# A change to a kernel

A Trainium2 kernel in Tile for eight cores. Each change is traced through the code before it is run; then its result is given, and at the end why.

## The inputs

From the reference program:

~~~python
kernel_name = 'mk_seq_preln_d1_jaxref_r8_f33dcc'
~~~

The reference program's inputs, by name, type and shape, before any split over the cores:

~~~text
L0_attn_X: bfloat16 [1, 2048, 256]
L0_attn_ln_g: bfloat16 [256]
L0_attn_ln_b: bfloat16 [256]
L0_attn_Wq: bfloat16 [256, 256]
L0_attn_bq: bfloat16 [256]
L0_attn_Wk: bfloat16 [256, 256]
L0_attn_bk: bfloat16 [256]
L0_attn_Wv: bfloat16 [256, 256]
L0_attn_bv: bfloat16 [256]
L0_attn_Wo: bfloat16 [256, 256]
L0_attn_bo: bfloat16 [256]
L0_ffn_SU_ug: bfloat16 [256]
L0_ffn_SU_dp: bfloat16 [1024]
L0_ffn_Wscale_ug: bfloat16 [2048]
L0_ffn_Wscale_dp: bfloat16 [256]
L0_ffn_W_up: bfloat16 [1024, 256]
L0_ffn_W_gate: bfloat16 [1024, 256]
L0_ffn_W_down: bfloat16 [256, 1024]
~~~

## The kernel

This version passes the check below.

~~~python
import itertools
import numpy as np
import ml_dtypes
import concourse.bass as bass
from concourse import mybir
dt = mybir.dt
AF = mybir.ActivationFunctionType
ALU = mybir.AluOpType
AX = mybir.AxisListType
BF, F32, I32 = dt.bfloat16, dt.float32, dt.int32
G = [list(range(8))]
NEG = -1.0e9
EPS = 1e-5
MARGIN = 280.0
KEYS = 64
LMAX = 1e30
def _had(n):
    h = np.array([[1.0]], np.float32)
    while h.shape[0] < n:
        h = np.block([[h, h], [h, -h]])
    return h
def _blk(a):
    return a.reshape(2, 128, 256).transpose(1, 0, 2).reshape(128, 512)
_CW = {}
NC0 = 128 * 3 + 36
def _consts():
    p = np.arange(128)
    tri = np.where(p[:, None] > p[None, :], NEG, 0.0)
    sel = np.zeros((128, 2, 17), np.float32)
    hm = np.zeros((128, 2), np.float32)
    for h in range(2):
        hm[32 * h:32 * h + 32, h] = 1.0
        for r in range(17):
            sel[32 * h + r, h, r] = 1.0
    parts = [
        ("ident", np.eye(128)),
        ("tri", tri),
        ("maskq", np.concatenate([tri.T[:, 0:64]] * 2, 1)),
        ("sel", sel.reshape(128, 34)),
        ("hm", hm),
        ("H", _blk(_had(256) / 16.0)),
        ("Hp", _had(128)),
        ("Hn", -_had(128)),
    ]
    off = 0
    for n, a in parts:
        _CW[n] = (off, off + a.shape[1])
        off += a.shape[1]
    return np.concatenate([a for _, a in parts], 1).astype(np.float32).astype(ml_dtypes.bfloat16)
def input_shard_spec():
    ax = ("core_a", "core_b", "hbm")
    return {
        "L0_attn_Wq": (None, ax),
        "L0_attn_Wk": (None, ax),
        "L0_attn_Wv": (None, ax),
        "L0_attn_bq": (ax,),
        "L0_attn_bk": (ax,),
        "L0_attn_bv": (ax,),
        "L0_ffn_W_up": (ax, None),
        "L0_ffn_W_gate": (ax, None),
        "L0_ffn_W_down": (ax, None),
        "L0_ffn_Wscale_dp": (ax,),
    }
def kernel(tc, ins, outs):
    nc = tc.nc
    V, A, T, P, SY = nc.vector, nc.scalar, nc.tensor, nc.gpsimd, nc.sync
    I = {k.split("_", 1)[1]: v for k, v in ins.items()}
    out = outs[0]
    cdram = nc.inline_tensor(_consts(), name="consts")
    ncw = cdram.shape[1]
    eng = mybir.EngineType
    with (
        tc.tile_pool(name="sb", bufs=1) as sb,
        tc.tile_pool(name="wk", bufs=2) as wk,
        tc.tile_pool(name="pp", bufs=4) as pp,
        tc.tile_pool(name="psS", bufs=2, space=bass.MemoryType.PSUM) as psS,
        tc.tile_pool(name="psA", bufs=1, space=bass.MemoryType.PSUM) as psA,
        tc.tile_pool(name="psM", bufs=3, space=bass.MemoryType.PSUM) as psM,
    ):
        def m(shape, d, name):
            return psM.tile(shape, d, name=name, tag="m")
        def cc(n, a=None, b=None):
            o, e = _CW[n]
            return cst[:, o + (a or 0): (e if b is None else o + b)]
        def gather(dst, src):
            with tc.collective(replica_groups=G, shared_outs=[dst], sems=1) as cl:
                (r,) = cl.sems
                inc = cl.remote_dma_broadcast_einops(dst, src, remote_sem=r, repeat="R p f -> S p R f")
                cl.wait_inc(r, inc, acquire=[dst])
        pid = SY.partition_id()
        xs = sb.tile([128, 2, 256], BF, name="xs")
        xr = I["attn_X"][0].rearrange("(c r j) d -> r c j d", c=4, r=8)
        for t in range(2):
            SY.dma_start(xs[:, t, :], xr[bass.ds(pid, 1), 2 * t:2 * t + 2].rearrange("r c j d -> (r c) j d"))
        cst = sb.tile([128, ncw], BF, name="cst")
        A.dma_start(cst[:, 0:NC0], cdram[:, 0:NC0])
        wraw = sb.tile([128, 3, 2, 32], BF, name="wraw")
        for i, n in enumerate("qkv"):
            A.dma_start(wraw[:, i], I[f"attn_W{n}"].rearrange("(k p) c -> p k c", p=128))
        gb = sb.tile([128, 2, 2], BF, name="gb")
        A.dma_start(gb[:, 0, :], I["attn_ln_g"].rearrange("(k p) -> p k", p=128))
        A.dma_start(gb[:, 1, :], I["attn_ln_b"].rearrange("(k p) -> p k", p=128))
        braw = sb.tile([1, 3, 32], BF, name="braw")
        for i, n in enumerate("qkv"):
            SY.dma_start(braw[:, i, :], I[f"attn_b{n}"].rearrange("(o c) -> o c", o=1))
        SY.dma_start(cst[:, NC0:ncw], cdram[:, NC0:ncw])
        wsu = sb.tile([128, 2, 1], BF, name="wsu")
        wn = sb.tile([128, 2, 256], BF, name="wn")
        wsd = sb.tile([32, 1], BF, name="wsd")
        wd = sb.tile([32, 1024], BF, name="wd")
        su = sb.tile([128, 2], BF, name="su")
        sd = sb.tile([128, 8], BF, name="sd")
        x4 = sb.tile([64, 4, 256], BF, name="x4")
        bob = sb.tile([64, 256], BF, name="bob")
        wo = sb.tile([128, 2, 256], BF, name="wo")
        SY.dma_start(wsu[:], I["ffn_Wscale_ug"].rearrange("(g r p) -> p g r", g=2, r=8)[:, :, bass.ds(pid, 1)])
        SY.dma_start(wn[:, 0, :], I["ffn_W_up"][:, :])
        SY.dma_start(wn[:, 1, :], I["ffn_W_gate"][:, :])
        SY.dma_start(su[:], I["ffn_SU_ug"].rearrange("(k p) -> p k", p=128))
        SY.dma_start(wd[:], I["ffn_W_down"][:, :])
        SY.dma_start(wsd[:], I["ffn_Wscale_dp"].rearrange("(p o) -> p o", o=1))
        SY.dma_start(sd[:], I["ffn_SU_dp"].rearrange("(k p) -> p k", p=128))
        SY.dma_start(bob[:], I["attn_bo"].rearrange("(o d) -> o d", o=1).to_broadcast([64, 256]))
        SY.dma_start(x4[:].unsqueeze(1), xr[bass.ds(pid, 1)].rearrange("r c j d -> j r c d"))
        SY.dma_start(wo[:], I["attn_Wo"].rearrange("(k p) d -> p k d", p=128))
        wqk = sb.tile([128, 2, 2, 128], BF, name="wqk")
        brow = sb.tile([1, 2, 128], BF, name="brow")
        onesr = sb.tile([1, 128], BF, name="onesr")
        onec = sb.tile([64, 1], BF, name="onec")
        gbf = sb.tile([128, 2, 2], F32, name="gbf")
        bcol = sb.tile([128, 4], F32, name="bcol")
        hmf = sb.tile([128, 2], F32, name="hmf")
        bvb = sb.tile([128, 32], F32, name="bvb")
        nb = sb.tile([128, 2, 256], BF, name="nb")
        xnT = sb.tile([128, 2, 2, 2, 64], BF, name="xnT")
        xa = [sb.tile([128, 8, 2, 64], BF, name=f"xa{c}") for c in range(2)]
        xa23 = sb.tile([128, 8, 2, 2, 64], BF, name="xa23")
        mhalf = sb.tile([128, 1], F32, name="mhalf")
        qT = [sb.tile([128, 512], BF, name=f"qT{c}") for c in range(4)]
        kT = [sb.tile([128, 512], BF, name=f"kT{c}") for c in range(4)]
        va = [sb.tile([128, 4, 2, 32], BF, name=f"va{c}") for c in range(4)]
        cm = [sb.tile([128, 4, 128], BF, name=f"cm{c}") for c in range(4)]
        kz = sb.tile([128, 2, KEYS], BF, name="kz")
        xb = sb.tile([64, 4, 256], F32, name="xb")
        flg = sb.tile([64, 4, 16], F32, name="flg")
        acc_sb = [sb.tile([64, 512], BF, name=f"acc{c}") for c in range(4)]
        ans = [sb.tile([64, 8, 32], BF, name=f"an{c}") for c in range(4)]
        rcv = [sb.tile([64, 8, 32], BF, name=f"rcv{c}") for c in range(4)]
        flall = sb.tile([64, 8, 2], BF, name="flall")
        wall = sb.tile([128, 8, 768], BF, name="wall")
        oall = [sb.tile([64, 8, 256], BF, name=f"oall{c}") for c in range(4)]
        def tok(c, k):
            return xa[c][:, :, k, :] if c < 2 else xa23[:, :, c - 2, k, :]
        def clear(c):
            P.memset(va[c][:], 0.0)
            P.memset(va[c][:, :, :, 16:17], 1.0)
            P.memset(cm[c][:], 0.0)
        mvs = [sb.tile([128, 2], F32, name=f"mv{t}") for t in range(2)]
        rss = [sb.tile([128, 1], F32, name=f"rs{t}") for t in range(2)]
        def stats(t):
            st = wk.tile([128, 6], F32, name="st")
            V.bn_stats(st[:], xs[:, t, :])
            V.bn_aggr(mvs[t][:], st[:])
            ve = wk.tile([128, 1], F32, name="ve")
            V.tensor_scalar(ve[:], mvs[t][:, 1:2], 1.0 + EPS, EPS * EPS, ALU.mult, ALU.add)
            P.tensor_tensor(rss[t][:], ve[:], mhalf[:], ALU.pow)
        def own(t):
            V.tensor_scalar(nb[:, t, :], xs[:, t, :], mvs[t][:, 0:1], rss[t][:], ALU.subtract, ALU.mult)
            pt = m([128, 2, 2, 64], BF, "pt")
            for k in range(2):
                T.transpose(pt[:, k].rearrange("p c n -> p (c n)"), nb[:, t, 128 * k:128 * k + 128], cc("ident"))
            for k in range(2):
                V.tensor_scalar(xnT[:, t, :, k, :], pt[:, k], gbf[:, 0, k:k + 1], gbf[:, 1, k:k + 1], ALU.mult, ALU.add)
            if t == 0:
                for c in range(2):
                    gather(xa[c][:].rearrange("p R k n -> p R (k n)"), xnT[:, 0, c].rearrange("p k n -> p (k n)"))
            else:
                gather(xa23[:].rearrange("p R c k n -> p R (c k n)"), xnT[:, 1].rearrange("p c k n -> p (c k n)"))
        def biases():
            pb_ = m([128, 34], F32, "pbias")
            for i in range(2):
                T.matmul(pb_[:, i:i + 1], lhsT=brow[:, i, :], rhs=onesr[:, 0:1], start=True, stop=True)
            T.matmul(pb_[:, 2:34], lhsT=onesr[:], rhs=braw[:, 2, :], start=True, stop=True)
            V.tensor_copy(bcol[:, 0:2], pb_[:, 0:2])
            V.tensor_copy(hmf[:], cc("hm"))
            V.tensor_scalar(bcol[:, 2:4], hmf[:], pb_[:, 1:2], None, ALU.mult)
            V.tensor_copy(bvb[:], pb_[:, 2:34])
        def proj_mm(c):
            pq = m([128, 512], F32, "pq")
            for k in range(2):
                T.matmul(pq[:], lhsT=wqk[:, 0, k, :], rhs=tok(c, k), start=k == 0, stop=k == 1)
            pk = m([128, 512], F32, "pk")
            for k in range(2):
                T.matmul(pk[:], lhsT=wqk[:, 1, k, :], rhs=tok(c, k), start=k == 0, stop=k == 1)
            return pq, pk
        def proj_evac(c, ps):
            pq, pk = ps
            V.tensor_scalar(qT[c][:], pq[:], bcol[:, 0:1], None, ALU.add)
            if c == 0:
                for h in range(2):
                    A.activation(kz[:, h], pk[:, 0:KEYS], AF.Identity, bias=bcol[:, 2 + h:3 + h], scale=hmf[:, h:h + 1])
                A.activation(kT[c][:], pk[:], AF.Identity, bias=bcol[:, 1:2])
            else:
                V.tensor_scalar(kT[c][:], pk[:], bcol[:, 1:2], None, ALU.add)
        def proj_max(c):
            mx = wk.tile([128, 4, 2], F32, name="mx")
            pm = m([128, 4, 2, KEYS], F32, "pm")
            for j in range(4):
                first = c == 0 and j == 0
                T.matmul(pm[:, j], lhsT=qT[c][:, 128 * j:128 * j + 128], rhs=kz[:], start=True, stop=not first)
                if first:
                    T.matmul(pm[:, j].rearrange("p h n -> p (h n)"), lhsT=cc("ident"), rhs=cc("maskq"), start=False, stop=True)
            V.tensor_reduce(mx[:], pm[:], axis=AX.X, op=ALU.max)
            V.tensor_scalar(cm[c][:, :, 0:64].rearrange("p j (h r) -> p j h r", h=2)[:, :, :, 16], mx[:], -1.0, -MARGIN,
                            ALU.mult, ALU.add)
        def proj_shift(c):
            ps = m([128, 4, 128], F32, "ps")
            for j in range(4):
                T.matmul(ps[:, j, :], lhsT=cm[c][:, j, :], rhs=cc("ident"), start=True, stop=True)
            V.tensor_tensor(qT[c][:], ps[:].rearrange("p j n -> p (j n)"), qT[c][:], ALU.add)
        def project(c):
            ps = proj_mm(c)
            proj_evac(c, ps)
            yield
            yield
            proj_max(c)
            yield
            proj_shift(c)
            yield
            yield from values(c)
        def values(c):
            pv = m([128, 4, 32], F32, "pv")
            for j in range(4):
                for e in range(2):
                    po = pv[64 * e:64 * e + 64, j, :]
                    for k in range(2):
                        T.matmul(po, lhsT=tok(c, k)[:, 2 * j + e, :],
                                 rhs=wraw[:, 2, k, :], start=k == 0, stop=k == 1)
            V.tensor_tensor(va[c][:, :, :, 0:16], pv[:].rearrange("p j (h r) -> p j h r", h=2),
                            bvb[:].rearrange("p (h r) -> p h r", h=2).unsqueeze(1).to_broadcast([128, 4, 2, 16]), ALU.add)
            yield
        accs, Ss, prs = {}, {}, {}
        def span(c, kb):
            return max(0, 128 * (kb - 4 * c))
        def scores(c, kb):
            kc, kj, q0, diag = kb // 4, kb % 4, span(c, kb), kb >= 4 * c
            S = Ss[c, kb] = psS.tile([128, 2, 512], F32, name="S", tag="S")
            if diag:
                for h in range(2):
                    T.matmul(S[:, h, q0:q0 + 128], lhsT=cc("ident"), rhs=cc("tri"), start=True, stop=True)
                for h in range(2):
                    p = slice(32 * h, 32 * h + 32)
                    T.matmul(S[:, h, q0:q0 + 128], lhsT=kT[kc][p, 128 * kj:128 * kj + 128], rhs=qT[c][p, q0:q0 + 128],
                             start=False, stop=True, skip_group_check=True)
                q0 += 128
            if q0 < 512:
                for h in range(2):
                    p = slice(32 * h, 32 * h + 32)
                    T.matmul(S[:, h, q0:512], lhsT=kT[kc][p, 128 * kj:128 * kj + 128], rhs=qT[c][p, q0:512],
                             start=True, stop=True, skip_group_check=True)
        def exps(c, kb):
            q0 = span(c, kb)
            pr = prs[c, kb] = pp.tile([128, 2, 512], BF, name="pr")
            A.activation(pr[:, :, q0:512], Ss.pop((c, kb))[:, :, q0:512], AF.Exp, scale=0.25)
        def av(c, kb):
            kc, kj, q0, nkb = kb // 4, kb % 4, span(c, kb), 4 * c + 4
            if kb == 0:
                accs[c] = psA.tile([128, 512], F32, name="acc", tag="acc")
            pr = prs.pop((c, kb))
            for h in range(2):
                T.matmul(accs[c][32 * h:32 * h + 32, q0:512], lhsT=va[kc][:, kj, h, :], rhs=pr[:, h, q0:512],
                         start=kb == 0, stop=kb == nkb - 1, tile_position=(0, 32 * h))
            if kb == nkb - 1:
                if c < 3:
                    V.tensor_copy(acc_sb[c][:], accs[c][0:64, :])
                else:
                    V.tensor_copy(acc_sb[c][:, 0:256], accs[c][0:64, 0:256])
                    A.copy(acc_sb[c][:, 256:512], accs[c][0:64, 256:512])
        def fin(c):
            pf = m([64, 8, 2, 17], F32, "pf")
            for s in range(8):
                T.matmul(pf[:, s].rearrange("p h r -> p (h r)"), lhsT=acc_sb[c][:, 64 * s:64 * s + 64], rhs=cc("sel")[0:64],
                         start=True, stop=True)
            rl = wk.tile([64, 8, 2], F32, name="rl")
            V.reciprocal(rl[:], pf[:, :, :, 16])
            V.tensor_tensor(ans[c][:].rearrange("p s (h r) -> p s h r", h=2), pf[:, :, :, 0:16],
                            rl[:].unsqueeze(3).to_broadcast([64, 8, 2, 16]), ALU.mult)
            V.tensor_scalar(flg[:, c].rearrange("p (s h) -> p s h", s=8), pf[:, :, :, 16], LMAX, None, ALU.is_le)
            with tc.collective(replica_groups=G, shared_outs=[rcv[c][:]], sems=1) as cl:
                (r,) = cl.sems
                inc = cl.remote_dma_broadcast_einops(rcv[c][:], ans[c][:], remote_sem=r, rearrange="R p S f -> S p R f")
                cl.wait_inc(r, inc, acquire=[rcv[c][:]])
            if c == 3:
                fl = wk.tile([64, 2], BF, name="fl")
                V.tensor_reduce(fl[:, 0:1], flg[:].rearrange("p c s -> p (c s)"), axis=AX.X, op=ALU.min)
                V.tensor_copy(fl[:, 1:2], fl[:, 0:1])
                gather(flall[:], fl[:])
            yield
        def prep():
            wsuf = sb.tile([128, 2, 1], F32, name="wsuf")
            suf = sb.tile([128, 2], F32, name="suf")
            wdf = sb.tile([32, 1], F32, name="wdf")
            wsc = sb.tile([128, 2, 256], BF, name="wsc")
            wds = sb.tile([32, 1024], BF, name="wds")
            P.tensor_copy(wsuf[:], wsu[:])
            P.tensor_copy(suf[:], su[:])
            P.tensor_scalar(wdf[:], wsd[:], 1.0 / 64, 1.0, ALU.mult, ALU.mult)
            for g in range(2):
                P.tensor_scalar(wsc[:, g, :], wn[:, g, :], wsuf[:, g, :], 1.0, ALU.mult, ALU.mult)
            P.tensor_scalar(wds[:], wd[:], wdf[:], 1.0, ALU.mult, ALU.mult)
            P.tensor_tensor(xb[:], x4[:], bob[:].unsqueeze(1).to_broadcast([64, 4, 256]), ALU.add)
            mine = sb.tile([128, 768], BF, name="mine")
            yield
            pw = m([128, 2, 2, 128], BF, "pw")
            for k in range(2):
                for g in range(2):
                    T.transpose(pw[:, k, g, :], wsc[:, g, 128 * k:128 * k + 128], cc("ident"))
            wT = sb.tile([128, 2, 256], BF, name="wT")
            V.tensor_copy(wT[:], pw[:].rearrange("p k g n -> p k (g n)"))
            yield
            pd = m([128, 8, 32], BF, "pd")
            for j in range(8):
                T.transpose(pd[:, j, :], wds[:, 128 * j:128 * j + 128], cc("ident")[0:32, 0:32])
            wdt = sb.tile([128, 8, 32], BF, name="wdt")
            V.tensor_copy(wdt[:], pd[:])
            yield
            ph1 = m([128, 2, 256], F32, "ph1")
            for k in range(2):
                for j in range(2):
                    T.matmul(ph1[:, k, :], lhsT=cc("H", 256 * j + 128 * k, 256 * j + 128 * k + 128), rhs=wT[:, j, :],
                             start=j == 0, stop=j == 1)
            for k in range(2):
                V.tensor_scalar(mine[:, 256 * k:256 * k + 256], ph1[:, k, :], suf[:, k:k + 1], None, ALU.mult)
            yield
            ph = m([128, 8, 32], F32, "ph")
            h8 = _had(8)
            for i in range(8):
                for j in range(8):
                    T.matmul(ph[:, i, :], lhsT=cc("Hp" if h8[i, j] > 0 else "Hn"), rhs=wdt[:, j, :],
                             start=j == 0, stop=j == 7)
                if i % 2:
                    yield
            V.tensor_tensor(mine[:, 512:768].rearrange("p (i o) -> p i o", i=8), ph[:],
                            sd[:].unsqueeze(2).to_broadcast([128, 8, 32]), ALU.mult)
            gather(wall[:], mine[:])
        def tail(c):
            pa = m([128, 2, 64], BF, "pa")
            for k in range(2):
                T.transpose(pa[:, k, :], rcv[c][:, 4 * k:4 * k + 4, :].rearrange("p r f -> p (r f)"), cc("ident")[0:64, 0:64])
            aT = wk.tile([128, 2, 64], BF, name="aT")
            V.tensor_copy(aT[:], pa[:])
            yield
            px = m([64, 256], F32, "px")
            for k in range(2):
                T.matmul(px[:], lhsT=aT[:, k, :], rhs=wo[:, k, :], start=k == 0, stop=k == 1)
            x2 = wk.tile([64, 256], F32, name="x2")
            V.tensor_tensor(x2[:], px[:], xb[:, c, :], ALU.add)
            st = wk.tile([64, 6], F32, name="st2")
            V.bn_stats(st[:], x2[:])
            mv = wk.tile([64, 2], F32, name="mv2")
            V.bn_aggr(mv[:], st[:])
            ve = wk.tile([64, 1], F32, name="ve2")
            V.tensor_scalar(ve[:], mv[:, 1:2], EPS, None, ALU.add)
            rs = wk.tile([64, 1], F32, name="rs2")
            P.tensor_tensor(rs[:], ve[:], mhalf[0:64, :], ALU.pow)
            yield
            yield
            n = wk.tile([64, 256], BF, name="n")
            V.tensor_scalar(n[:], x2[:], mv[:, 0:1], rs[:], ALU.subtract, ALU.mult)
            yield
            pn = m([128, 2, 64], BF, "pn")
            for k in range(2):
                T.transpose(pn[:, k, :], n[:, 128 * k:128 * k + 128], cc("ident")[0:64, 0:64])
            u = wk.tile([128, 2, 64], BF, name="u")
            V.tensor_copy(u[:], pn[:])
            yield
            pg = m([128, 8, 64], F32, "pg")
            for i in range(8):
                for k in range(2):
                    T.matmul(pg[:, i, :], lhsT=wall[:, i, 256 * k + 128:256 * k + 256], rhs=u[:, k, :], start=k == 0, stop=k == 1)
            yield
            th = wk.tile([128, 8, 64], F32, name="th")
            A.activation(th[:], pg[:], AF.Tanh, scale=0.5)
            pup = m([128, 8, 64], F32, "pup")
            for i in range(8):
                for k in range(2):
                    T.matmul(pup[:, i, :], lhsT=wall[:, i, 256 * k:256 * k + 128], rhs=u[:, k, :], start=k == 0, stop=k == 1)
            z1 = wk.tile([128, 8, 64], F32, name="z1")
            V.scalar_tensor_tensor(z1[:], th[:], 1.0, pg[:], ALU.add, ALU.mult)
            yield
            z = wk.tile([128, 8, 64], BF, name="z")
            V.tensor_tensor(z[:], z1[:], pup[:], ALU.mult)
            yield
            po = m([64, 256], F32, "po")
            for i in range(8):
                T.matmul(po[:], lhsT=z[:, i, :], rhs=wall[:, :, 512 + 32 * i:544 + 32 * i], start=i == 0, stop=i == 7)
            os_ = wk.tile([64, 256], BF, name="os")
            V.tensor_tensor(os_[:], po[:], x2[:], ALU.add)
            gather(oall[c][:], os_[:])
            SY.dma_start(out[0, 512 * c:512 * c + 512].rearrange("(r j) d -> j r d", r=8), oall[c][:])
            yield
        def run(*gs):
            for _ in itertools.chain(*gs):
                pass
        warm = sb.tile([128, 512], BF, name="warm")
        def heat(n):
            if n:
                w = psA.tile([128, 512], F32, name="heat", tag="acc")
                for _ in range(n):
                    T.matmul(w[:], lhsT=warm[:, 0:128], rhs=warm[:], start=True, stop=True)
        with tc.manual_schedule(engines={eng.PE, eng.Activation, eng.DVE, eng.Pool}):
            V.memset(warm[:], 0.0)
            P.memset(mhalf[:], -0.5)
            P.memset(brow[:], 0.0)
            P.memset(brow[:, 1, 0:64].rearrange("o (g r) -> o g r", r=32)[:, :, 16:17], 1.0)
            P.memset(onesr[:], 1.0)
            P.memset(onec[:], 1.0)
            P.memset(wqk[:], 0.0)
            clear(0)
            heat(10)
            stats(0)
            for i in range(2):
                A.copy(wqk[:, i, :, 0:64].rearrange("p k (h r) -> p k h r", h=2)[:, :, :, 0:16],
                       wraw[:, i].rearrange("p k (h r) -> p k h r", h=2))
            V.tensor_copy(gbf[:], gb[:])
            own(0)
            stats(1)
            for i in range(2):
                P.tensor_copy(brow[:, i, 0:64].rearrange("o (h r) -> o h r", h=2)[:, :, 0:16],
                              braw[:, i, :].rearrange("o (h r) -> o h r", h=2))
            biases()
            own(1)
            clear(1)
            heat(3)
            a0 = proj_mm(0)
            proj_evac(0, a0)
            run(values(0))
            heat(3)
            proj_max(0)
            a1 = proj_mm(1)
            heat(2)
            proj_shift(0)
            proj_evac(1, a1)
            clear(2)
            clear(3)
            heat(2)
            steps = [(c, kb) for c in range(4) for kb in range(4 * c + 4)]
            fill = {n: [] for n in range(len(steps))}
            def put(g, *at):
                for n in at:
                    fill[n].append(g)
            def each(f, *a):
                f(*a)
                yield
            put(each(proj_max, 1), 0)
            put(each(proj_shift, 1), 1)
            put(values(1), 2)
            put(prep(), 2, 3, 4, 5, 6, 7, 8, 9, 10, 11)
            put(fin(0), 6)
            put(project(2), 5, 6, 7, 9, 10)
            put(tail(0), *range(11, 23))
            put(fin(1), 15)
            put(project(3), 16, 17, 18, 20, 21)
            put(tail(1), *range(21, 34))
            put(fin(2), 27)
            put(tail(2), *range(31, 40))
            scores(*steps[0])
            for n, (c, kb) in enumerate(steps):
                for g in fill[n]:
                    next(g, None)
                if n + 1 < len(steps):
                    scores(*steps[n + 1])
                exps(c, kb)
                if n:
                    av(*steps[n - 1])
            av(*steps[-1])
            run(*[g for n in fill for g in fill[n]], fin(3), tail(3))
~~~

## The check

Each version is built for the chip and then run in the instruction-level simulator with its race detector on. The run must end, and the outputs must be finite and agree with the reference within bounds. A version can fail by a data race, a semaphore race, a deadlock, NaN or inf, wrong values, a read of memory that it has not written, or a refusal by the build. The simulator fills memory that was never written with NaN and refuses most reads of bytes that still belong to an earlier tile. Tile gives a tile its slot at its first write; tiles of one tag take their slots in the order in which the code first writes them, while other ready work may be reordered; a deadlock over slots is found when the kernel is built.

## Change 1, to the kernel above

~~~diff
--- before.py
+++ after.py
@@ -22,25 +22,23 @@
 def _blk(a):
     return a.reshape(2, 128, 256).transpose(1, 0, 2).reshape(128, 512)
 _CW = {}
-NC0 = 128 * 3 + 36
+NC0 = 128 * 3 + 2
 def _consts():
     p = np.arange(128)
     tri = np.where(p[:, None] > p[None, :], NEG, 0.0)
-    sel = np.zeros((128, 2, 17), np.float32)
     hm = np.zeros((128, 2), np.float32)
     for h in range(2):
         hm[32 * h:32 * h + 32, h] = 1.0
-        for r in range(17):
-            sel[32 * h + r, h, r] = 1.0
+    half = np.concatenate([np.eye(128)[:, 64 * (r % 2):64 * (r % 2) + 64] for r in range(8)], 1)
     parts = [
         ("ident", np.eye(128)),
         ("tri", tri),
         ("maskq", np.concatenate([tri.T[:, 0:64]] * 2, 1)),
-        ("sel", sel.reshape(128, 34)),
         ("hm", hm),
         ("H", _blk(_had(256) / 16.0)),
         ("Hp", _had(128)),
         ("Hn", -_had(128)),
+        ("half", half),
     ]
     off = 0
     for n, a in parts:
@@ -67,7 +65,7 @@
     I = {k.split("_", 1)[1]: v for k, v in ins.items()}
     out = outs[0]
     cdram = nc.inline_tensor(_consts(), name="consts")
-    ncw = cdram.shape[1]
+    ncw = cdram.shape[1] - 512
     eng = mybir.EngineType
     with (
         tc.tile_pool(name="sb", bufs=1) as sb,
@@ -94,16 +92,27 @@
             SY.dma_start(xs[:, t, :], xr[bass.ds(pid, 1), 2 * t:2 * t + 2].rearrange("r c j d -> (r c) j d"))
         cst = sb.tile([128, ncw], BF, name="cst")
         A.dma_start(cst[:, 0:NC0], cdram[:, 0:NC0])
-        wraw = sb.tile([128, 3, 2, 32], BF, name="wraw")
-        for i, n in enumerate("qkv"):
-            A.dma_start(wraw[:, i], I[f"attn_W{n}"].rearrange("(k p) c -> p k c", p=128))
+        wqk = sb.tile([128, 2, 2, 128], BF, name="wqk")
+        brow = sb.tile([1, 2, 128], BF, name="brow")
+        V.memset(wqk[:], 0.0)
+        V.memset(brow[:], 0.0)
+        V.memset(brow[:, 1, 0:64].rearrange("o (g r) -> o g r", r=32)[:, :, 16:17], 1.0)
+        for i, n in enumerate("qk"):
+            for h in range(2):
+                A.dma_start(wqk[:, i, :, 32 * h:32 * h + 16],
+                            I[f"attn_W{n}"][:, 16 * h:16 * h + 16].rearrange("(k p) c -> p k c", p=128))
         gb = sb.tile([128, 2, 2], BF, name="gb")
         A.dma_start(gb[:, 0, :], I["attn_ln_g"].rearrange("(k p) -> p k", p=128))
         A.dma_start(gb[:, 1, :], I["attn_ln_b"].rearrange("(k p) -> p k", p=128))
-        braw = sb.tile([1, 3, 32], BF, name="braw")
-        for i, n in enumerate("qkv"):
-            SY.dma_start(braw[:, i, :], I[f"attn_b{n}"].rearrange("(o c) -> o c", o=1))
+        for i, n in enumerate("qk"):
+            SY.dma_start(brow[:, i, 0:64].rearrange("o (h r) -> o h r", h=2)[:, :, 0:16],
+                         I[f"attn_b{n}"].rearrange("(o h r) -> o h r", o=1, h=2))
+        wv = sb.tile([128, 2, 32], BF, name="wv")
+        SY.dma_start(wv[:], I["attn_Wv"].rearrange("(k p) c -> p k c", p=128))
+        bv = sb.tile([1, 32], BF, name="bv")
+        SY.dma_start(bv[:], I["attn_bv"].rearrange("(o c) -> o c", o=1))
         SY.dma_start(cst[:, NC0:ncw], cdram[:, NC0:ncw])
+        hs = sb.tile([128, 64], BF, name="hs")
         wsu = sb.tile([128, 2, 1], BF, name="wsu")
         wn = sb.tile([128, 2, 256], BF, name="wn")
         wsd = sb.tile([32, 1], BF, name="wsd")
@@ -122,11 +131,11 @@
         SY.dma_start(sd[:], I["ffn_SU_dp"].rearrange("(k p) -> p k", p=128))
         SY.dma_start(bob[:], I["attn_bo"].rearrange("(o d) -> o d", o=1).to_broadcast([64, 256]))
         SY.dma_start(x4[:].unsqueeze(1), xr[bass.ds(pid, 1)].rearrange("r c j d -> j r c d"))
+        SY.dma_start(hs[:].unsqueeze(1), cdram[:, ncw:ncw + 512].rearrange("p (r n) -> p r n", r=8)[:, bass.ds(pid, 1), :])
         SY.dma_start(wo[:], I["attn_Wo"].rearrange("(k p) d -> p k d", p=128))
-        wqk = sb.tile([128, 2, 2, 128], BF, name="wqk")
-        brow = sb.tile([1, 2, 128], BF, name="brow")
+        warm = sb.tile([128, 512], BF, name="warm")
         onesr = sb.tile([1, 128], BF, name="onesr")
-        onec = sb.tile([64, 1], BF, name="onec")
+        onec = sb.tile([128, 1], BF, name="onec")
         gbf = sb.tile([128, 2, 2], F32, name="gbf")
         bcol = sb.tile([128, 4], F32, name="bcol")
         hmf = sb.tile([128, 2], F32, name="hmf")
@@ -137,16 +146,15 @@
         xa23 = sb.tile([128, 8, 2, 2, 64], BF, name="xa23")
         mhalf = sb.tile([128, 1], F32, name="mhalf")
         qT = [sb.tile([128, 512], BF, name=f"qT{c}") for c in range(4)]
-        kT = [sb.tile([128, 512], BF, name=f"kT{c}") for c in range(4)]
+        kT = [sb.tile([128, 2, 512], BF, name=f"kT{c}") for c in range(4)]
         va = [sb.tile([128, 4, 2, 32], BF, name=f"va{c}") for c in range(4)]
         cm = [sb.tile([128, 4, 128], BF, name=f"cm{c}") for c in range(4)]
         kz = sb.tile([128, 2, KEYS], BF, name="kz")
         xb = sb.tile([64, 4, 256], F32, name="xb")
-        flg = sb.tile([64, 4, 16], F32, name="flg")
-        acc_sb = [sb.tile([64, 512], BF, name=f"acc{c}") for c in range(4)]
-        ans = [sb.tile([64, 8, 32], BF, name=f"an{c}") for c in range(4)]
-        rcv = [sb.tile([64, 8, 32], BF, name=f"rcv{c}") for c in range(4)]
-        flall = sb.tile([64, 8, 2], BF, name="flall")
+        flg = sb.tile([128, 4, 8], F32, name="flg")
+        ans = [sb.tile([128, 8, 32], BF, name=f"an{c}") for c in range(4)]
+        rcv = [sb.tile([128, 8, 32], BF, name=f"rcv{c}") for c in range(4)]
+        flall = sb.tile([128, 8, 2], BF, name="flall")
         wall = sb.tile([128, 8, 768], BF, name="wall")
         oall = [sb.tile([64, 8, 256], BF, name=f"oall{c}") for c in range(4)]
         def tok(c, k):
@@ -172,16 +180,21 @@
             for k in range(2):
                 V.tensor_scalar(xnT[:, t, :, k, :], pt[:, k], gbf[:, 0, k:k + 1], gbf[:, 1, k:k + 1], ALU.mult, ALU.add)
             if t == 0:
-                for c in range(2):
-                    gather(xa[c][:].rearrange("p R k n -> p R (k n)"), xnT[:, 0, c].rearrange("p k n -> p (k n)"))
+                with tc.collective(replica_groups=G, shared_outs=[xa[0][:], xa[1][:]], sems=2) as cl:
+                    for c in range(2):
+                        inc = cl.remote_dma_broadcast_einops(
+                            xa[c][:].rearrange("p R k n -> p R (k n)"), xnT[:, 0, c].rearrange("p k n -> p (k n)"),
+                            remote_sem=cl.sems[c], repeat="R p f -> S p R f")
+                    for c in range(2):
+                        cl.wait_inc(cl.sems[c], inc, acquire=[xa[c][:]])
             else:
                 gather(xa23[:].rearrange("p R c k n -> p R (c k n)"), xnT[:, 1].rearrange("p c k n -> p (c k n)"))
         def biases():
             pb_ = m([128, 34], F32, "pbias")
             for i in range(2):
                 T.matmul(pb_[:, i:i + 1], lhsT=brow[:, i, :], rhs=onesr[:, 0:1], start=True, stop=True)
-            T.matmul(pb_[:, 2:34], lhsT=onesr[:], rhs=braw[:, 2, :], start=True, stop=True)
-            V.tensor_copy(bcol[:, 0:2], pb_[:, 0:2])
+            T.matmul(pb_[:, 2:34], lhsT=onesr[:], rhs=bv[:], start=True, stop=True)
+            V.tensor_copy(bcol[:, 0:1], pb_[:, 0:1])
             V.tensor_copy(hmf[:], cc("hm"))
             V.tensor_scalar(bcol[:, 2:4], hmf[:], pb_[:, 1:2], None, ALU.mult)
             V.tensor_copy(bvb[:], pb_[:, 2:34])
@@ -199,9 +212,11 @@
             if c == 0:
                 for h in range(2):
                     A.activation(kz[:, h], pk[:, 0:KEYS], AF.Identity, bias=bcol[:, 2 + h:3 + h], scale=hmf[:, h:h + 1])
-                A.activation(kT[c][:], pk[:], AF.Identity, bias=bcol[:, 1:2])
-            else:
-                V.tensor_scalar(kT[c][:], pk[:], bcol[:, 1:2], None, ALU.add)
+            for h in range(2):
+                if c == 0:
+                    A.activation(kT[c][:, h], pk[:], AF.Identity, bias=bcol[:, 2 + h:3 + h], scale=hmf[:, h:h + 1])
+                else:
+                    V.tensor_scalar(kT[c][:, h], pk[:], hmf[:, h:h + 1], bcol[:, 2 + h:3 + h], ALU.mult, ALU.add)
         def proj_max(c):
             mx = wk.tile([128, 4, 2], F32, name="mx")
             pm = m([128, 4, 2, KEYS], F32, "pm")
@@ -235,7 +250,7 @@
                     po = pv[64 * e:64 * e + 64, j, :]
                     for k in range(2):
                         T.matmul(po, lhsT=tok(c, k)[:, 2 * j + e, :],
-                                 rhs=wraw[:, 2, k, :], start=k == 0, stop=k == 1)
+                                 rhs=wv[:, k, :], start=k == 0, stop=k == 1)
             V.tensor_tensor(va[c][:, :, :, 0:16], pv[:].rearrange("p j (h r) -> p j h r", h=2),
                             bvb[:].rearrange("p (h r) -> p h r", h=2).unsqueeze(1).to_broadcast([128, 4, 2, 16]), ALU.add)
             yield
@@ -245,57 +260,43 @@
         def scores(c, kb):
             kc, kj, q0, diag = kb // 4, kb % 4, span(c, kb), kb >= 4 * c
             S = Ss[c, kb] = psS.tile([128, 2, 512], F32, name="S", tag="S")
-            if diag:
-                for h in range(2):
-                    T.matmul(S[:, h, q0:q0 + 128], lhsT=cc("ident"), rhs=cc("tri"), start=True, stop=True)
-                for h in range(2):
-                    p = slice(32 * h, 32 * h + 32)
-                    T.matmul(S[:, h, q0:q0 + 128], lhsT=kT[kc][p, 128 * kj:128 * kj + 128], rhs=qT[c][p, q0:q0 + 128],
-                             start=False, stop=True, skip_group_check=True)
-                q0 += 128
-            if q0 < 512:
-                for h in range(2):
-                    p = slice(32 * h, 32 * h + 32)
-                    T.matmul(S[:, h, q0:512], lhsT=kT[kc][p, 128 * kj:128 * kj + 128], rhs=qT[c][p, q0:512],
-                             start=True, stop=True, skip_group_check=True)
+            for h in range(2):
+                T.matmul(S[:, h, q0:512], lhsT=kT[kc][:, h, 128 * kj:128 * kj + 128], rhs=qT[c][:, q0:512],
+                         start=True, stop=not diag)
+                if diag:
+                    T.matmul(S[:, h, q0:q0 + 128], lhsT=cc("ident"), rhs=cc("tri"), start=False, stop=True)
         def exps(c, kb):
             q0 = span(c, kb)
             pr = prs[c, kb] = pp.tile([128, 2, 512], BF, name="pr")
             A.activation(pr[:, :, q0:512], Ss.pop((c, kb))[:, :, q0:512], AF.Exp, scale=0.25)
         def av(c, kb):
-            kc, kj, q0, nkb = kb // 4, kb % 4, span(c, kb), 4 * c + 4
+            kc, kj = kb // 4, kb % 4
             if kb == 0:
-                accs[c] = psA.tile([128, 512], F32, name="acc", tag="acc")
+                accs[c] = psA.tile([128, 4, 2, 17], F32, name="acc", tag="acc")
+                T.matmul(accs[c][:].rearrange("p j h r -> p (j h r)"), lhsT=warm[:, 0:128], rhs=warm[:, 0:136], start=True, stop=True)
             pr = prs.pop((c, kb))
-            for h in range(2):
-                T.matmul(accs[c][32 * h:32 * h + 32, q0:512], lhsT=va[kc][:, kj, h, :], rhs=pr[:, h, q0:512],
-                         start=kb == 0, stop=kb == nkb - 1, tile_position=(0, 32 * h))
-            if kb == nkb - 1:
-                if c < 3:
-                    V.tensor_copy(acc_sb[c][:], accs[c][0:64, :])
-                else:
-                    V.tensor_copy(acc_sb[c][:, 0:256], accs[c][0:64, 0:256])
-                    A.copy(acc_sb[c][:, 256:512], accs[c][0:64, 256:512])
-        def fin(c):
-            pf = m([64, 8, 2, 17], F32, "pf")
-            for s in range(8):
-                T.matmul(pf[:, s].rearrange("p h r -> p (h r)"), lhsT=acc_sb[c][:, 64 * s:64 * s + 64], rhs=cc("sel")[0:64],
-                         start=True, stop=True)
-            rl = wk.tile([64, 8, 2], F32, name="rl")
-            V.reciprocal(rl[:], pf[:, :, :, 16])
-            V.tensor_tensor(ans[c][:].rearrange("p s (h r) -> p s h r", h=2), pf[:, :, :, 0:16],
-                            rl[:].unsqueeze(3).to_broadcast([64, 8, 2, 16]), ALU.mult)
-            V.tensor_scalar(flg[:, c].rearrange("p (s h) -> p s h", s=8), pf[:, :, :, 16], LMAX, None, ALU.is_le)
+            for j in range(max(0, kb - 4 * c), 4):
+                for h in range(2):
+                    T.matmul(accs[c][:, j, h, :], lhsT=pr[:, h, 128 * j:128 * j + 128], rhs=va[kc][:, kj, h, 0:17],
+                             start=False, stop=True, skip_group_check=True)
+            if kb == 4 * c + 3:
+                rl = wk.tile([128, 4, 2], F32, name="rl")
+                V.reciprocal(rl[:], accs[c][:, :, :, 16])
+                for e in range(2):
+                    V.tensor_tensor(ans[c][:].rearrange("p (j e) (h r) -> p j e h r", e=2, h=2)[:, :, e], accs[c][:, :, :, 0:16],
+                                    rl[:].unsqueeze(3).to_broadcast([128, 4, 2, 16]), ALU.mult)
+                V.tensor_scalar(flg[:, c].rearrange("p (s h) -> p s h", h=2), accs[c][:, :, :, 16], LMAX, None, ALU.is_le)
+                send(c)
+        def send(c):
             with tc.collective(replica_groups=G, shared_outs=[rcv[c][:]], sems=1) as cl:
                 (r,) = cl.sems
                 inc = cl.remote_dma_broadcast_einops(rcv[c][:], ans[c][:], remote_sem=r, rearrange="R p S f -> S p R f")
                 cl.wait_inc(r, inc, acquire=[rcv[c][:]])
             if c == 3:
-                fl = wk.tile([64, 2], BF, name="fl")
+                fl = wk.tile([128, 2], BF, name="fl")
                 V.tensor_reduce(fl[:, 0:1], flg[:].rearrange("p c s -> p (c s)"), axis=AX.X, op=ALU.min)
                 V.tensor_copy(fl[:, 1:2], fl[:, 0:1])
                 gather(flall[:], fl[:])
-            yield
         def prep():
             wsuf = sb.tile([128, 2, 1], F32, name="wsuf")
             suf = sb.tile([128, 2], F32, name="suf")
@@ -344,9 +345,10 @@
                             sd[:].unsqueeze(2).to_broadcast([128, 8, 32]), ALU.mult)
             gather(wall[:], mine[:])
         def tail(c):
-            pa = m([128, 2, 64], BF, "pa")
-            for k in range(2):
-                T.transpose(pa[:, k, :], rcv[c][:, 4 * k:4 * k + 4, :].rearrange("p r f -> p (r f)"), cc("ident")[0:64, 0:64])
+            pa = m([128, 2, 64], F32, "pa")
+            for k in range(2):
+                T.matmul(pa[:, k, :], lhsT=rcv[c][:, 4 * k:4 * k + 4, :].rearrange("p r f -> p (r f)"), rhs=hs[:],
+                         start=True, stop=True)
             aT = wk.tile([128, 2, 64], BF, name="aT")
             V.tensor_copy(aT[:], pa[:])
             yield
@@ -402,7 +404,6 @@
         def run(*gs):
             for _ in itertools.chain(*gs):
                 pass
-        warm = sb.tile([128, 512], BF, name="warm")
         def heat(n):
             if n:
                 w = psA.tile([128, 512], F32, name="heat", tag="acc")
@@ -411,24 +412,15 @@
         with tc.manual_schedule(engines={eng.PE, eng.Activation, eng.DVE, eng.Pool}):
             V.memset(warm[:], 0.0)
             P.memset(mhalf[:], -0.5)
-            P.memset(brow[:], 0.0)
-            P.memset(brow[:, 1, 0:64].rearrange("o (g r) -> o g r", r=32)[:, :, 16:17], 1.0)
             P.memset(onesr[:], 1.0)
             P.memset(onec[:], 1.0)
-            P.memset(wqk[:], 0.0)
             clear(0)
-            heat(10)
+            heat(11)
             stats(0)
-            for i in range(2):
-                A.copy(wqk[:, i, :, 0:64].rearrange("p k (h r) -> p k h r", h=2)[:, :, :, 0:16],
-                       wraw[:, i].rearrange("p k (h r) -> p k h r", h=2))
+            stats(1)
             V.tensor_copy(gbf[:], gb[:])
+            biases()
             own(0)
-            stats(1)
-            for i in range(2):
-                P.tensor_copy(brow[:, i, 0:64].rearrange("o (h r) -> o h r", h=2)[:, :, 0:16],
-                              braw[:, i, :].rearrange("o (h r) -> o h r", h=2))
-            biases()
             own(1)
             clear(1)
             heat(3)
@@ -456,13 +448,10 @@
             put(each(proj_shift, 1), 1)
             put(values(1), 2)
             put(prep(), 2, 3, 4, 5, 6, 7, 8, 9, 10, 11)
-            put(fin(0), 6)
             put(project(2), 5, 6, 7, 9, 10)
             put(tail(0), *range(11, 23))
-            put(fin(1), 15)
             put(project(3), 16, 17, 18, 20, 21)
             put(tail(1), *range(21, 34))
-            put(fin(2), 27)
             put(tail(2), *range(31, 40))
             scores(*steps[0])
             for n, (c, kb) in enumerate(steps):
@@ -474,4 +463,4 @@
                 if n:
                     av(*steps[n - 1])
             av(*steps[-1])
-            run(*[g for n in fill for g in fill[n]], fin(3), tail(3))
+            run(*[g for n in fill for g in fill[n]], tail(3))
~~~

### Trace

1. The diff, hunk by hunk.
 - Constants: `sel` goes, `half` (512 columns) comes last, `NC0` becomes 386, and `ncw` excludes `half`.
 - Loads: `wraw`/`braw` go. Wq, Wk, bq and bk land directly in the zeroed `wqk`/`brow`; `wv`, `bv` and `hs` are new.
 - Tiles: `kT` is [128,2,512]; `flg`, `ans`, `rcv` and `flall` have 128 partitions; `acc_sb` goes.
 - `own(0)`: one collective with two semaphores.
 - `biases`/`proj_evac`: `bcol[:,1]` is no longer written, and `kT` is masked per head.
 - `scores`: full K=128, with the mask added second.
 - `av`: queries on PSUM partitions, output [128,4,2,17] under tag `acc`; the normalisation and `send` move in from `fin`.
 - `tail`: the transpose becomes a matmul with `hs`.
 - The startup order changes and the `fin` puts go.

2. Constants. ident, tri, maskq and hm take 128+128+128+2 = 386 = `NC0`. H 512, Hp 128 and Hn 128 end at 1154, which is `ncw` with `half` removed. `half` is 8 blocks of 64 columns, so `cdram[:, ncw:ncw+512]` is exactly it. The `hs` source is [128,1,64] and so is `hs[:].unsqueeze(1)`. No `cc` call asks for `half` or `sel` any more.

3. Weight loads. `V.memset(wqk[:], 0.0)` precedes the DMAs into `wqk[:, i, :, 32 * h:32 * h + 16]`; Tile tracks that write-after-write. Destination [128,2,16] matches `[:, 16h:16h+16]` rearranged. For `brow`, destination [1,2,16] matches "(o h r)" with r=16, and the ones at columns 16 and 48 are outside the DMA columns 0-15 and 32-47. Columns 64-127 stay zero. The later P memsets and copies of these tiles are removed, so nothing overwrites the loaded values.

4. Is anything read under an old name? `wraw[:, 2]` became `wv`, `braw[:, 2]` became `bv`. `acc_sb` and `cc("sel")` occurred only in the replaced `av`/`fin`. `warm` is now declared earlier and still zeroed by `V.memset(warm[:], 0.0)` before `heat(11)`. `bcol[:, 1:2]` is unwritten; the remaining readers use `bcol[:, 0:1]` and `bcol[:, 2 + h:3 + h]`, both written in `biases`, before any `proj_evac`.

5. Masked keys. For h=0, rows 0-31 get pk+bias with row 16 = 1, and the others get 0·pk+0 = 0. With `qT` finite on all 128 rows (zero weights and bias above 63, `cm` zero there), the K=128 product equals the former 32-row product, shift row included. `V.tensor_scalar` takes two F32 pointer scalars and one PSUM tensor, which is legal.

6. `scores` on a diagonal, c=0, kb=1: q0=128. The first matmul writes columns 128:512 with start, stop=False; the second adds tri to 128:256 with start=False, stop=True. Each h owns a whole 2 KiB bank, so neither start touches the other. The bits of 128:256 are set by the first matmul, so the mask adds there. At kb=3 both ranges are 384:512; at c=1, kb=0 there is no mask and stop=True. Does the narrower closing matmul leave 256:512 open for the read in `exps`? On the chip stop has no effect, as the Trainium skill's PSUM page says of `last_mm`. How the group check counts regions is not printed. `skip_group_check` is absent here, while present in `av`, where the group is already closed. If groups are tracked per bank the pair is a proper open and close; this remains a risk without a demonstrated failure.

7. `av` accumulation. The tile is 136 fp32 = 544 bytes, one bank. At kb=0 a product of zeros from `warm` with start=True writes all 136 columns on 128 partitions and sets their bits. Would a later group's start clear them? All later matmuls into it use start=False, so each adds. The skill's PSUM page warns about a second `first_mm` in a bank; there is none here.
 - c=0: kb=0 does j=0..3, kb=1 j=1..3, kb=3 only j=3.
 - c=2, kb=5: all four j.
 - c=3, kb=15: j=3 only, where `pr` is written on 384:512, exactly what is read.
 Operands are lhsT [128,128] and rhs [128,17], giving [128,17]; column 16 of `va` is the ones column, so it gives the row sum.

8. Slot of `acc`, bufs=1. The next chunk's zero matmul waits for the reciprocal, two multiplies and the flag op on V. These stand in `av(c, last)`, ahead of the next first write, and need nothing PE issues later. No cycle. PSUM totals 4+1+3 = 8 banks. Tag `m` loses the `pf` tiles and gains none; `pbias` moves ahead of `pt` and is drained by V at once.

9. Normalisation. `ans` viewed (j e)(h r) and sliced at e is [128,4,2,16], equal to `accs[:, :, :, 0:16]` and the broadcast `rl`. `flg[:, c]` is 8 wide, viewed [128,4,2], matching column 16. Each V op has one PSUM input. The shift keeps at least one exponent near -70, so the sum is positive in fp32 and its reciprocal finite.

10. Routing. Token 64·R+n of a chunk is block j=R//2, partition 64·(R%2)+n. Slot s=2j+e carries all 128 partitions of block j. Core s receives it and `hs` selects partitions 64·(s%2)+n. `rcv` slices give lhsT [128 p, 128 (r f)], rhs [128,64], output [128,64], the same layout as the old transpose. The unused half is finite, so its zero products add nothing. `pa` is F32, 512 bytes, legal for a matmul.

11. Readiness in the step loop. send(0) is issued in n=4, tail(0) starts at 11; send(1) at n=12, tail(1) at 21; send(2) at n=24, tail(2) at 31; send(3) comes after the last `av`, then tail(3). Every `rcv` write is traced before its read. `ans[c]` and `rcv[c]` are distinct per c, so no reuse.

12. The two-semaphore collective. Each broadcast increments its own `cl.sems[c]` and each wait names its own semaphore and buffer. `inc` is kept from the second broadcast, but both have identical shapes. Nothing lets one increment satisfy the other wait. The body of the collective helper is not printed.

13. Startup. stats(0) and stats(1) use two slots each of `st` and `ve`. V waits in `own` on P's pow, which waits on V's earlier `ve`; no loop. `biases` needs only DMAs, memsets and hm inside `cst[:, 0:386]`. SBUF: `kT` grows 4 KiB, `acc_sb` frees 4 KiB; the rest is small.

14. Weighing. No fault was found. The riskiest new accesses are the narrower mask matmul in `scores`, whose numbers hold because the first matmul set the bits, and the accumulator, which the `warm` matmul with `start=True` initialises. The remaining doubt is the group check. The forecast is that the version passes.

Verdict before the run: it passes the check (chance of passing: 77 in 100).

### Result

The version passed the check.

## Why change 1 passed

A near version produced NaN or inf:

~~~text
concourse.bass_interp.WorkerFailure: Worker process crashed during simulation: 1 (exit code 1), 2 (exit code 1), 3 (exit code 1), 4 (exit code 1), 5 (exit code 1), 6 (exit code 1), 7 (exit code 1), 8 (exit code 1)
Worker 1 raised bass_rust.NonfiniteError: rl_470 has 592 nonfinite elements, 3.61328125%
(The other workers' errors are in this exception's `raised`, and on stderr.)
~~~

From that version to this one:

~~~diff
--- before.py
+++ after.py
@@ -134,4 +134,5 @@
         SY.dma_start(hs[:].unsqueeze(1), cdram[:, ncw:ncw + 512].rearrange("p (r n) -> p r n", r=8)[:, bass.ds(pid, 1), :])
         SY.dma_start(wo[:], I["attn_Wo"].rearrange("(k p) d -> p k d", p=128))
+        warm = sb.tile([128, 512], BF, name="warm")
         onesr = sb.tile([1, 128], BF, name="onesr")
         onec = sb.tile([128, 1], BF, name="onec")
@@ -273,9 +274,10 @@
             if kb == 0:
                 accs[c] = psA.tile([128, 4, 2, 17], F32, name="acc", tag="acc")
+                T.matmul(accs[c][:].rearrange("p j h r -> p (j h r)"), lhsT=warm[:, 0:128], rhs=warm[:, 0:136], start=True, stop=True)
             pr = prs.pop((c, kb))
             for j in range(max(0, kb - 4 * c), 4):
                 for h in range(2):
                     T.matmul(accs[c][:, j, h, :], lhsT=pr[:, h, 128 * j:128 * j + 128], rhs=va[kc][:, kj, h, 0:17],
-                             start=kb == 0, stop=kb == 4 * c + j, skip_group_check=True)
+                             start=False, stop=True, skip_group_check=True)
             if kb == 4 * c + 3:
                 rl = wk.tile([128, 4, 2], F32, name="rl")
@@ -403,5 +405,4 @@
             for _ in itertools.chain(*gs):
                 pass
-        warm = sb.tile([128, 512], BF, name="warm")
         def heat(n):
             if n:
~~~

The easiest place to break is the new accumulator. Eight outputs `accs[c][:, j, h, :]` of 17 columns share one bank and all 128 partitions.

The skill's PSUM page gives the rule: a start clears the written-bits of the whole 2 KiB bank in each quadrant written, and a later matmul without start overwrites where the bit is clear.

The near version used `start=kb == 0` on each output, so each of eight starts cleared the bits set by the ones before it. After kb=0 only j=3, h=1 kept its bits. The next matmul of the other outputs overwrote the kb=0 sum; for c=0, j=0 there is no next one.

Here one product of `warm` zeros with `start=True` writes all 136 columns and sets every bit, and `start=False` elsewhere then only adds.

The message names `rl`, the reciprocal of column 16. The shift in `proj_max` is taken over the first 64 keys, all in kb=0. Losing that block likely leaves sums that underflow to zero, so the reciprocal is infinite; the message does not print the sums. Moving the `warm` declaration is inert, since `av` is called only after both places.

On a chip. No chip run of this version is shown, and a pass in the simulator leaves that open.

The trace in hindsight. The forecast was right. Step 7 decided it: it asked whether a later start would clear the bits and closed that with `start=False` on every later matmul. Its trips recount correctly. The pass settles, for build and simulator, step 6's doubt about the narrower mask matmul without `skip_group_check`. Step 12 rested on the collective helper, whose body is not printed; the pass shows no semaphore race there in the simulator. Step 9's finite reciprocal depends on kb=0 surviving, which step 7 supplies.

To carry over. When several accumulation groups are packed into disjoint columns of one PSUM bank on the same partitions and are open together, check that only one start reaches that bank, before all the additions, since each start clears the bits of the others.
